# A change to a kernel

A Trainium2 kernel in Tile. Each change is traced through the code before it is run; then its result is given, and at the end why.

## The inputs

From the reference program:

~~~python
kernel_name = 'mk_prb_d1_jaxref_r4_a6d52a'
~~~

The reference program's inputs, by name, type and shape:

~~~text
L0_attn_x: float32 [1, 4096, 256]
L0_attn_Wq: float32 [256, 256]
L0_attn_bq: float32 [256]
L0_attn_Wk: float32 [256, 256]
L0_attn_bk: float32 [256]
L0_attn_Wv: float32 [256, 256]
L0_attn_bv: float32 [256]
L0_attn_Wo: float32 [256, 256]
L0_attn_bo: float32 [256]
L0_attn_gamma: float32 [256]
L0_attn_beta: float32 [256]
L0_attn_W1: float32 [256, 1024]
L0_attn_b1: float32 [1024]
L0_attn_W2: float32 [1024, 256]
L0_attn_b2: float32 [256]
L0_ffn_gate_w: float32 [8, 256]
L0_ffn_gate_b: float32 [8]
L0_ffn_up_w: float32 [8, 816, 256]
L0_ffn_up_b: float32 [8, 816]
L0_ffn_gp_w: float32 [8, 816, 256]
L0_ffn_gp_b: float32 [8, 816]
L0_ffn_down_w: float32 [8, 256, 816]
L0_ffn_down_b: float32 [8, 256]
~~~

## The kernel

This version passes the check below.

~~~python
from contextlib import ExitStack
import concourse.bass as bass
import concourse.tile as tile
from concourse import mybir
from concourse.masks import make_identity
from concourse._compat import with_exitstack
F32 = mybir.dt.float32
F16 = mybir.dt.float16
I32 = mybir.dt.int32
AF = mybir.ActivationFunctionType
ALU = mybir.AluOpType
AX = mybir.AxisListType
ET = mybir.EngineType
PSUM = bass.MemoryType.PSUM
P = 128
S = 4096
D = 256
DC = D // P
H = 8
DH = D // H
WIN = 64
F1 = 1024
FC1 = F1 // P
E = 8
FE = 816
FCE = -(-FE // P)
FP = FCE * P
NT = S // P
G = 512
NG = S // G
TG = G // P
B = 2 * P
TB = B // P
BLOCKS = (2 * S - E) // B + E
MOST = S // B
HALF = BLOCKS * TB
GW, UW, BW = 0, DC * FP, 2 * DC * FP
GU = BW + 2 * FCE
DN = FCE * D + D
HQ = 4
AHEAD = 3
EPS = 1e-5
MASKED = -1e30
LOWEST = -3e38
@with_exitstack
def block_kernel(ctx: ExitStack, tc: tile.TileContext, a: dict, out: bass.AP):
    nc = tc.nc
    right = tc.default_side
    left = bass.opposite_side(right)
    def pool(stack, name, side=left, bufs=1, **kw):
        return stack.enter_context(
            tc.tile_pool(name=name, bufs=bufs, side=side, reuse_waits="tile", **kw)
        )
    const = pool(ctx, "const")
    small = pool(ctx, "small", bufs=2)
    wexp = pool(ctx, "wexp", bufs=2)
    dram = ctx.enter_context(tc.tile_pool(name="dram", bufs=1, space=bass.MemoryType.DRAM))
    psm = ctx.enter_context(tc.tile_pool(name="psm", bufs=7, space=PSUM))
    pso = ctx.enter_context(tc.tile_pool(name="pso", bufs=1, space=PSUM))
    xnd = dram.tile([S, D], F32, tag="xnd", name="xnd")
    x1d = dram.tile([S, D], F32, tag="x1d", name="x1d")
    done = dram.tile([BLOCKS * B, D], F32, tag="done", name="done")
    def rows(table, at, n):
        return table[at * P : (at + n) * P, :].rearrange("(t p) d -> p t d", p=P)
    def bank(name):
        return psm.tile([P, G], F32, tag="bank", name=name)
    def halves(pb):
        return pb.rearrange("p (t n) -> p t n", t=2)
    ident = const.tile([P, P], F32, tag="ident", name="ident")
    make_identity(nc, ident)
    def column(name, n):
        t = const.tile([P, n], F32, tag=name, name=name)
        nc.scalar.dma_start(out=t, in_=a[name])
        return t
    def row(name, n=D, where=const, queue=nc.scalar):
        t = where.tile([P, n], F32, tag=name, name=name)
        queue.dma_start(out=t, in_=a[name].partition_broadcast(P))
        return t
    def matrix(where, name, n, chunks, queue=nc.scalar):
        t = where.tile([P, chunks, n], F32, tag=name, name=name)
        queue.dma_start(out=t, in_=a[name].rearrange("(c p) n -> p c n", p=P))
        return t
    gate_w = matrix(const, "gate_w", P // TG, DC)
    gate_b = row("gate_b", E)
    bq, bk = column("bq", DC), column("bk", DC)
    slot = [const.tile([P, NT], I32, tag=f"slot{k}", name=f"slot{k}") for k in range(2)]
    share = [const.tile([P, NT], F32, tag=f"share{k}", name=f"share{k}") for k in range(2)]
    expert = const.tile([P, BLOCKS], I32, tag="expert", name="expert")
    token = const.tile([P, HALF], I32, tag="token", name="token")
    mv2 = const.tile([P, NT, 2], F32, tag="mv2", name="mv2")
    def bcast(ap, n, at):
        shape = list(ap.shape)
        shape.insert(at, n)
        return ap.unsqueeze(at).to_broadcast(shape)
    def rstd_of(mv, n, name):
        ve = small.tile([P, n], F32, tag=f"ve{n}", name=f"ve_{name}")
        nc.vector.tensor_scalar(ve, mv[:, :, 1], EPS, None, ALU.add)
        y = small.tile([P, n], F32, tag=f"y{n}", name=f"y_{name}")
        nc.scalar.activation(y, ve, AF.Sqrt)
        nc.vector.reciprocal(y, y)
        t = small.tile([P, n], F32, tag=f"t{n}", name=f"t_{name}")
        nc.vector.tensor_tensor(t, y, y, ALU.mult)
        nc.vector.tensor_tensor(t, t, ve, ALU.mult)
        nc.vector.tensor_scalar(t, t, -0.5, 1.5, ALU.mult, ALU.add)
        r = small.tile([P, n], F32, tag=f"r{n}", name=f"r_{name}")
        nc.vector.tensor_tensor(r, y, t, ALU.mult)
        return r
    def moments(mv, x, name):
        st = small.tile([P, 6], F32, tag="st", name=f"st_{name}")
        nc.vector.bn_stats(st, x)
        nc.vector.bn_aggr(mv, st)
    order = ctx.enter_context(ExitStack())
    order.enter_context(tc.manual_schedule(engines={ET.PE}))
    def load_gu(b):
        e = nc.sync.value_load(expert[0:1, b : b + 1], min_val=0, max_val=E - 1)
        w = wexp.tile([P, GU], F32, tag="wg", name=f"wg{b}")
        nc.sync.dma_start(
            out=w, in_=a["gate_up"][bass.ds(e, 1), :, :].rearrange("e p n -> p (e n)")
        )
        return w
    def load_down(b):
        e = nc.sync.value_load(expert[0:1, b : b + 1], min_val=0, max_val=E - 1)
        w = wexp.tile([P, DN], F32, tag="wd", name=f"wd{b}")
        nc.sync.dma_start(out=w, in_=a["down"][bass.ds(e, 1), :, :].rearrange("e p n -> p (e n)"))
        return w
    att = ctx.enter_context(ExitStack())
    wqkv = pool(att, "wqkv", right)
    Wk, Wq = matrix(wqkv, "Wk", D, DC), matrix(wqkv, "Wq", D, DC)
    Wv, Wo = matrix(wqkv, "Wv", D, DC), matrix(wqkv, "Wo", D, DC)
    bv, bo = row("bv", where=wqkv), row("bo", where=wqkv)
    bqs = wqkv.tile([P, DC], F32, tag="bqs", name="bqs")
    nc.vector.tensor_scalar(bqs, bq, float(DH) ** -0.5, None, ALU.mult)
    xnT = wqkv.tile([P, DC, S + 2 * WIN], F32, tag="xnT", name="xnT")
    nc.gpsimd.memset(xnT[:, :, 0:WIN], 0.0)
    nc.gpsimd.memset(xnT[:, :, S + WIN :], 0.0)
    mask = wqkv.tile([P, 4, 2 * P], F32, tag="mask", name="mask")
    nc.gpsimd.memset(mask, 0.0)
    for kind in range(4):
        def keep(base, step, channel, m=mask[:, kind, :]):
            nc.gpsimd.affine_select(
                out=m,
                in_=m,
                compare_op=ALU.is_ge,
                fill=MASKED,
                base=base,
                pattern=[[step, 2 * P]],
                channel_multiplier=channel,
            )
        keep(0, 1, -1)
        keep(2 * WIN, -1, 1)
        if kind == 0:
            keep(-WIN, 1, 0)
        if kind == 3:
            keep(2 * P - WIN - 1, -1, 0)
    kv = pool(att, "kv", right)
    kts, qts, vts = {}, {}, {}
    def project(w, lo, n, name):
        for c in range(DC):
            pb = bank(f"{name}_{c}")
            for k in range(DC):
                nc.tensor.matmul(
                    pb[:, 0:n],
                    w[:, k, c * P : (c + 1) * P],
                    xnT[:, k, lo : lo + n],
                    start=(k == 0),
                    stop=(k == DC - 1),
                )
            yield c, pb
    def keys(g):
        n = G if g < NG else P
        if g < NG:
            kts[g] = kv.tile([P, DC, G + P], F32, tag="kt", name=f"kt{g}", bufs=AHEAD + 1)
        for c, pb in project(Wk, g * G, n, f"k{g}"):
            if g < NG:
                nc.scalar.activation(kts[g][:, c, 0:G], pb, AF.Identity, bias=bk[:, c : c + 1])
            if g > 0:
                nc.scalar.activation(
                    kts[g - 1][:, c, G:], pb[:, 0:P], AF.Identity, bias=bk[:, c : c + 1]
                )
    def queries(g, early):
        qts[g] = kv.tile([P, DC, G], F32, tag="qt", name=f"qt{g}", bufs=AHEAD)
        for c, pb in project(Wq, WIN + g * G, G, f"q{g}"):
            if early:
                nc.scalar.activation(
                    qts[g][:, c, :],
                    pb,
                    AF.Identity,
                    bias=bqs[:, c : c + 1],
                    scale=float(DH) ** -0.5,
                )
            else:
                nc.vector.tensor_scalar(
                    qts[g][:, c, :], pb, bq[:, c : c + 1], float(DH) ** -0.5, ALU.add, ALU.mult
                )
    def values(b, n):
        vt = kv.tile([P, n, D], F32, tag=f"vt{n}", name=f"vt{b}", bufs=8 if n == 2 else 1)
        pb = halves(bank(f"v{b}"))
        for t in range(n):
            for k in range(DC):
                nc.tensor.matmul(
                    pb[:, t, :],
                    xnT[:, k, (b + t) * P : (b + t + 1) * P],
                    Wv[:, k, :],
                    start=(k == 0),
                    stop=(k == DC - 1),
                )
        nc.vector.tensor_tensor(vt, pb[:, 0:n, :], bcast(bv, n, 1), ALU.add)
        for t in range(n):
            vts[b + t] = vt[:, t, :]
    with ExitStack() as early:
        route = pool(early, "route")
        def cube(name):
            return route.tile([P, NT, E], F32, tag=name, name=name)
        def col(name):
            return route.tile([P, NT], F32, tag=name, name=name)
        lg = cube("lg")
        with ExitStack() as ln:
            xin = pool(ln, "xin", bufs=3)
            mvs, xs, xns = {}, {}, {}
            def stats(g):
                xs[g] = xin.tile([P, TG, D], F32, tag="x", name=f"x{g}")
                nc.sync.dma_start(out=xs[g], in_=rows(a["x"], g * TG, TG))
                mvs[g] = small.tile([P, TG, 2], F32, tag="mv", name=f"mv{g}")
                for t in range(TG):
                    moments(mvs[g][:, t, :], xs[g][:, t, :], f"a{g}_{t}")
            def normal(g):
                r = rstd_of(mvs[g], TG, f"a{g}")
                shift = small.tile([P, TG], F32, tag="shift", name=f"shift{g}")
                nc.vector.scalar_tensor_tensor(
                    shift, mvs[g][:, :, 0], -1.0, r, ALU.mult, ALU.mult
                )
                xns[g] = xin.tile([P, TG, D], F32, tag="xn", name=f"xn{g}", bufs=2)
                for t in range(TG):
                    nc.scalar.activation(
                        xns[g][:, t, :],
                        xs[g][:, t, :],
                        AF.Identity,
                        bias=shift[:, t : t + 1],
                        scale=r[:, t : t + 1],
                    )
                nc.sync.dma_start(out=rows(xnd, g * TG, TG), in_=xns[g])
            def turn(g):
                for c in range(DC):
                    pt = bank(f"ptx{g}_{c}")
                    for t in range(TG):
                        nc.tensor.transpose(
                            pt[:, t * P : (t + 1) * P], xns[g][:, t, c * P : (c + 1) * P], ident
                        )
                    to = xnT[:, c, WIN + g * G : WIN + (g + 1) * G]
                    if c % 2:
                        nc.vector.tensor_copy(to, pt)
                    else:
                        nc.scalar.copy(to, pt)
            def logits(g):
                pl = bank(f"pl{g}")
                n = P // TG
                for c in range(DC):
                    for t in range(TG):
                        lo = WIN + g * G + t * P
                        nc.tensor.matmul(
                            pl[t * n : (t + 1) * n, 0:P],
                            gate_w[:, c, :],
                            xnT[:, c, lo : lo + P],
                            start=(c == 0),
                            stop=(c == DC - 1),
                        )
                lt = route.tile([P, P], F32, tag="lt", name=f"lt{g}", bufs=2)
                nc.vector.tensor_copy(lt, pl[:, 0:P])
                nc.tensor.transpose(pl[:, P : 2 * P], lt, ident)
                nc.vector.tensor_tensor(
                    lg[:, g * TG : (g + 1) * TG, :],
                    pl[:, P : 2 * P].rearrange("p (t n) -> p t n", t=TG)[:, :, 0:E],
                    bcast(gate_b, TG, 1),
                    ALU.add,
                )
            between = {
                2: lambda: keys(0),
                3: lambda: queries(0, True),
                4: lambda: (values(0, 1), values(1, 2), values(3, 2)),
                5: lambda: keys(1),
            }
            stats(0)
            for g in range(NG):
                if g + 1 < NG:
                    stats(g + 1)
                normal(g)
                turn(g)
                if g > 0:
                    logits(g - 1)
                between.get(g, lambda: None)()
            logits(NG - 1)
        queries(1, True)
        values(5, 2)
        values(7, 2)
        keys(2)
        idx = route.tile([P, NT, E], F32, tag="idx", name="idx")
        for e in range(E):
            nc.gpsimd.memset(idx[:, :, e : e + 1], float(e - E))
        def wide(t):
            return bcast(t, E, 2)
        m1 = col("m1")
        nc.vector.tensor_reduce(m1, lg, AX.X, ALU.max)
        sc = cube("sc")
        nc.vector.tensor_tensor(sc, lg, wide(m1), ALU.subtract)
        nc.scalar.activation(sc, sc, AF.Exp)
        def largest(name, values, most):
            hot = cube(name)
            nc.vector.tensor_tensor(hot, values, wide(most), ALU.is_equal)
            nc.vector.tensor_tensor(hot, hot, idx, ALU.mult)
            first = col(f"{name}i")
            nc.vector.tensor_reduce(first, hot, AX.X, ALU.min)
            nc.vector.tensor_tensor(hot, idx, wide(first), ALU.is_equal)
            return hot
        hot1 = largest("hot1", lg, m1)
        rest = cube("rest")
        nc.vector.scalar_tensor_tensor(rest, hot1, LOWEST, lg, ALU.mult, ALU.add)
        m2 = col("m2")
        nc.vector.tensor_reduce(m2, rest, AX.X, ALU.max)
        hot2 = largest("hot2", rest, m2)
        both = cube("both")
        nc.vector.tensor_tensor(both, hot1, hot2, ALU.add)
        PAD = NT // 2
        run = [
            route.tile([P, PAD + NT, E], F32, tag=f"run{k}", name=f"run{k}") for k in range(2)
        ]
        for k in range(2):
            nc.gpsimd.memset(run[k][:, 0:PAD, :], 0.0)
        nc.vector.tensor_copy(run[0][:, PAD:, :], both)
        step, at = 1, 0
        while step < NT:
            nc.vector.tensor_tensor(
                run[1 - at][:, PAD:, :],
                run[at][:, PAD:, :],
                run[at][:, PAD - step : PAD + NT - step, :],
                ALU.add,
            )
            step, at = 2 * step, 1 - at
        upto = run[at]
        below = route.tile([P, P], F32, tag="below", name="below")
        ones = route.tile([P, P], F32, tag="ones", name="ones")
        nc.gpsimd.memset(ones, 1.0)
        nc.gpsimd.memset(below, 1.0)
        nc.gpsimd.affine_select(
            out=below,
            in_=below,
            compare_op=ALU.is_gt,
            fill=0.0,
            base=0,
            pattern=[[1, P]],
            channel_multiplier=-1,
        )
        count = bank("count")
        for k, m in enumerate((below, ones)):
            nc.tensor.matmul(
                count[:, k * E : (k + 1) * E], m, upto[:, PAD + NT - 1, :], start=True, stop=True
            )
        queries(2, True)
        values(9, 2)
        values(11, 2)
        edge = route.tile([P, MOST], F32, tag="edge", name="edge")
        for k in range(MOST):
            nc.gpsimd.memset(edge[:, k : k + 1], float(k * B))
        counts = route.tile([P, 2, E], F32, tag="counts", name="counts")
        nc.vector.tensor_copy(counts, count[:, 0 : 2 * E].rearrange("p (k e) -> p k e", k=2))
        more = route.tile([P, E, MOST], F32, tag="more", name="more")
        nc.vector.tensor_tensor(
            more, bcast(counts[:, 1, :], MOST, 2), bcast(edge, E, 1), ALU.is_gt
        )
        ends = [route.tile([P, E + E], F32, tag=f"ends{k}", name=f"ends{k}") for k in range(2)]
        for k in range(2):
            nc.gpsimd.memset(ends[k][:, 0:E], 0.0)
        nc.vector.tensor_reduce(ends[0][:, E:], more, AX.X, ALU.add)
        step, at = 1, 0
        while step < E:
            nc.vector.tensor_tensor(
                ends[1 - at][:, E:],
                ends[at][:, E:],
                ends[at][:, E - step : 2 * E - step],
                ALU.add,
            )
            step, at = 2 * step, 1 - at
        end = ends[at]
        base = route.tile([P, E], F32, tag="base", name="base")
        nc.vector.scalar_tensor_tensor(
            base, end[:, E - 1 : 2 * E - 1], float(B), counts[:, 0, :], ALU.mult, ALU.add
        )
        place = cube("place")
        nc.vector.tensor_tensor(place, upto[:, PAD:, :], both, ALU.subtract)
        nc.vector.tensor_tensor(place, place, bcast(base, NT, 1), ALU.add)
        def counted(name, pattern, base, channel, shape):
            whole = route.tile([P] + shape, I32, tag=f"{name}_i", name=f"{name}_i")
            nc.gpsimd.iota(whole, pattern, base=base, channel_multiplier=channel)
            t = route.tile([P] + shape, F16, tag=name, name=name)
            nc.gpsimd.tensor_copy(t, whole)
            return t
        row_of = counted("row_of", [[1, P]], 0, 0, [P])
        col_of = counted("col_of", [[1, HALF]], 0, 0, [HALF])
        number = counted("number", [[P, NT]], -S // 2, 1, [NT])
        hots = pool(early, "hots", bufs=2)
        found = bank("found")
        QT = NT // 2
        for k, hot in enumerate((hot1, hot2)):
            at_k = cube("at")
            nc.vector.tensor_tensor(at_k, hot, place, ALU.mult)
            slot_f = col("slot_f")
            nc.vector.tensor_reduce(slot_f, at_k, AX.X, ALU.add)
            nc.vector.tensor_copy(slot[k], slot_f)
            part = route.tile([P, 2, NT], I32, tag="part", name=f"part{k}")
            nc.vector.tensor_scalar(part[:, 0, :], slot[k], P - 1, None, ALU.bitwise_and)
            nc.vector.tensor_scalar(part[:, 1, :], slot[k], 7, None, ALU.arith_shift_right)
            part_f = route.tile([P, 2, NT], F16, tag="part_f", name=f"part_f{k}")
            nc.vector.tensor_copy(part_f, part)
            for h in range(2):
                q = slice(h * QT, (h + 1) * QT)
                in_row = hots.tile([P, QT, P], F16, tag="in_row", name=f"in_row{k}_{h}")
                nc.vector.tensor_tensor(
                    in_row, bcast(row_of, QT, 1), bcast(part_f[:, 0, q], P, 2), ALU.is_equal
                )
                in_col = hots.tile([P, QT, HALF], F16, tag="in_col", name=f"in_col{k}_{h}")
                nc.vector.tensor_tensor(
                    in_col, bcast(col_of, QT, 1), bcast(part_f[:, 1, q], HALF, 2), ALU.is_equal
                )
                nc.vector.tensor_tensor(in_col, in_col, bcast(number[:, q], HALF, 2), ALU.mult)
                for i in range(QT):
                    nc.tensor.matmul(
                        found[:, 0:HALF],
                        in_row[:, i, :],
                        in_col[:, i, :],
                        start=(k == 0 and h == 0 and i == 0),
                        stop=(k == 1 and h == 1 and i == QT - 1),
                    )
        nc.vector.tensor_scalar(token, found[:, 0:HALF], float(S // 2), None, ALU.add)
        blocks = route.tile([P, BLOCKS], F32, tag="blocks", name="blocks")
        for k in range(BLOCKS):
            nc.gpsimd.memset(blocks[:, k : k + 1], float(k))
        ended = route.tile([P, BLOCKS, E - 1], F32, tag="ended", name="ended")
        nc.vector.tensor_tensor(
            ended, bcast(blocks, E - 1, 2), bcast(end[:, E : 2 * E - 1], BLOCKS, 1), ALU.is_ge
        )
        expert_f = route.tile([P, BLOCKS], F32, tag="expert_f", name="expert_f")
        nc.vector.tensor_reduce(expert_f, ended, AX.X, ALU.add)
        nc.vector.tensor_copy(expert, expert_f)
        gus = {b: load_gu(b) for b in range(2)}
        downs = {0: load_down(0)}
        z = col("z")
        nc.vector.tensor_reduce(z, sc, AX.X, ALU.add)
        nc.vector.reciprocal(z, z)
        nc.vector.tensor_tensor(sc, sc, wide(z), ALU.mult)
        nc.vector.tensor_tensor(rest, sc, both, ALU.mult)
        tot = col("tot")
        nc.vector.tensor_reduce(tot, rest, AX.X, ALU.add)
        nc.vector.tensor_scalar(tot, tot, 1e-20, None, ALU.add)
        nc.vector.reciprocal(tot, tot)
        nc.vector.tensor_tensor(sc, rest, wide(tot), ALU.mult)
        for k, hot in enumerate((hot1, hot2)):
            of_k = cube("of")
            nc.vector.tensor_tensor(of_k, hot, sc, ALU.mult)
            nc.vector.tensor_reduce(share[k], of_k, AX.X, ALU.add)
    he = pool(ctx, "he", bufs=2)
    sp = pool(att, "sp", right, bufs=2)
    def gather(b):
        x = he.tile([P, TB, D], F32, tag="xs", name=f"xs{b}", bufs=3)
        for t in range(TB):
            i = b * TB + t
            nc.gpsimd.indirect_dma_start(
                out=x[:, t, :],
                out_offset=None,
                in_=xnd,
                in_offset=bass.IndirectOffsetOnAxis(ap=token[:, i : i + 1], axis=0),
            )
        return x
    def turned(b, x):
        pt = halves(bank(f"pts{b}"))
        for c in range(DC):
            for t in range(TB):
                nc.tensor.transpose(
                    pt[:, c, t * P : (t + 1) * P], x[:, t, c * P : (c + 1) * P], ident
                )
        xT = he.tile([P, DC, B], F32, tag="xsT", name=f"xsT{b}")
        nc.vector.tensor_copy(xT, pt)
        return xT
    def glu(b, f, w, xT, hT):
        pb = halves(bank(f"gu{b}_{f}"))
        for k, at in enumerate((GW, UW)):
            for c in range(DC):
                lo = at + c * FP + f * P
                nc.tensor.matmul(
                    pb[:, k, :],
                    w[:, lo : lo + P],
                    xT[:, c, :],
                    start=(c == 0),
                    stop=(c == DC - 1),
                )
        gb, ub = BW + f, BW + FCE + f
        gs = he.tile([P, B], F32, tag="gs", name=f"gs{b}_{f}", bufs=3)
        nc.scalar.activation(gs, pb[:, 0, :], AF.Identity, bias=w[:, gb : gb + 1])
        nc.vector.scalar_tensor_tensor(
            hT[:, f, :], pb[:, 1, :], w[:, ub : ub + 1], gs, ALU.add, ALU.mult
        )
    def silu(hT, lo, hi):
        nc.scalar.activation(hT[:, lo:hi, :], hT[:, lo:hi, :], AF.Silu)
    def down(b, w, hT):
        pd = halves(bank(f"pe{b}"))
        for t in range(TB):
            for f in range(FCE):
                nc.tensor.matmul(
                    pd[:, t, :],
                    hT[:, f, t * P : (t + 1) * P],
                    w[:, f * D : (f + 1) * D],
                    start=(f == 0),
                    stop=(f == FCE - 1),
                )
        y = he.tile([P, TB, D], F32, tag="y", name=f"y{b}")
        nc.vector.tensor_tensor(y, pd, bcast(w[:, FCE * D :], TB, 1), ALU.add)
        nc.sync.dma_start(out=rows(done, b * TB, TB), in_=y)
    def scores(i, hq):
        g = i // TG
        ps = [halves(bank(f"ps{i}_{hq}_{hh}")) for hh in range(HQ)]
        for j in range(2):
            lo = (i + j) % TG * P
            for hh in range(HQ):
                r = slice(hh * DH, (hh + 1) * DH)
                nc.tensor.matmul(
                    ps[hh][:, j, :],
                    qts[g][r, hq, lo : lo + P],
                    kts[g][r, hq, lo : lo + 2 * P],
                    start=True,
                    stop=True,
                )
        kind = 0 if i == 0 else 2 if i == NT - 2 else 1
        pr = sp.tile([P, HQ, 2, 2 * P], F32, tag="pr", name=f"pr{i}_{hq}")
        nm = sp.tile([P, 2, HQ], F32, tag="nm", name=f"nm{i}_{hq}")
        sums = sp.tile([P, 2, HQ], F32, tag="sums", name=f"sums{i}_{hq}")
        for hh in range(HQ):
            for j in range(2):
                nc.vector.tensor_tensor_reduce(
                    out=pr[:, hh, j, :],
                    in0=ps[hh][:, j, :],
                    in1=mask[:, kind + j, :],
                    scale=-1.0,
                    scalar=-LOWEST,
                    op0=ALU.add,
                    op1=ALU.min,
                    accum_out=nm[:, j, hh : hh + 1],
                )
        return pr, nm, sums
    def exps(pr, nm, sums, lo, hi):
        for n in range(lo, hi):
            hh, j = n // 2, n % 2
            nc.scalar.activation(
                pr[:, hh, j, :],
                pr[:, hh, j, :],
                AF.Exp,
                bias=nm[:, j, hh : hh + 1],
                scale=-1.0,
                accum_out=sums[:, j, hh : hh + 1],
            )
    def scale(i, hq, pr, sums):
        rec = sp.tile([P, 2, HQ], F32, tag="rec", name=f"rec{i}_{hq}")
        nc.vector.reciprocal(rec, sums)
        for j in range(2):
            for hh in range(HQ):
                nc.vector.tensor_scalar(
                    pr[:, hh, j, :], pr[:, hh, j, :], rec[:, j, hh : hh + 1], None, ALU.mult
                )
    def flip(i, hq, j, pr):
        prT = []
        for k in range(2):
            pb = bank(f"pT{i}_{hq}_{j}{k}")
            for hh in range(HQ):
                nc.tensor.transpose(
                    pb[:, hh * P : (hh + 1) * P], pr[:, hh, j, k * P : (k + 1) * P], ident
                )
            t = sp.tile([P, G], F32, tag="prT", name=f"prT{i}_{hq}_{j}{k}", bufs=4)
            if k:
                nc.vector.tensor_copy(t, pb)
            else:
                nc.scalar.copy(t, pb)
            prT.append(t)
        return prT
    def weigh(i, hq, j, prT, po):
        for k in range(2):
            for hh in range(HQ):
                h = hq * HQ + hh
                nc.tensor.matmul(
                    po[hh * DH : (hh + 1) * DH, j, hq, :],
                    vts[i + j + k][:, h * DH : (h + 1) * DH],
                    prT[k][:, hh * P : (hh + 1) * P],
                    start=(k == 0),
                    stop=(k == 1),
                )
    def outputs(i, j, po):
        oT = sp.tile([P, DC, P], F32, tag="oT", name=f"oT{i + j}")
        nc.scalar.copy(oT, po[:, j, :, :])
        return oT
    def residual(i):
        res = sp.tile([P, 2, D], F32, tag="res", name=f"res{i}")
        nc.sync.dma_start(out=res, in_=rows(xnd, i, 2))
        nc.gpsimd.tensor_tensor(res, res, bcast(bo, 2, 1), ALU.add)
        return res
    def closing(i, oTs, res):
        pw = halves(bank(f"wo{i}"))
        for j in range(2):
            for c in range(DC):
                nc.tensor.matmul(
                    pw[:, j, :], oTs[j][:, c, :], Wo[:, c, :], start=(c == 0), stop=(c == DC - 1)
                )
        nc.vector.tensor_tensor(res, pw, res, ALU.add)
        for j in range(2):
            moments(mv2[:, i + j, :], res[:, j, :], f"b{i + j}")
        nc.sync.dma_start(out=rows(x1d, i, 2), in_=res)
    def second_norm(g):
        acc = accp.tile([P, TG, D], F32, tag="acc", name=f"acc{g}")
        nc.sync.dma_start(out=acc, in_=rows(a["x"], g * TG, TG))
        nc.gpsimd.tensor_tensor(acc, acc, bcast(b2, TG, 1), ALU.add)
        x2 = accp.tile([P, TG, D], F32, tag="x2", name=f"x2_{g}", bufs=2)
        nc.sync.dma_start(out=x2, in_=rows(x1d, g * TG, TG))
        for t in range(TG):
            i = g * TG + t
            nc.vector.tensor_scalar(
                x2[:, t, :],
                x2[:, t, :],
                mv2[:, i, 0:1],
                r2[:, i : i + 1],
                ALU.subtract,
                ALU.mult,
            )
        nc.vector.tensor_tensor(x2, x2, bcast(gamma, TG, 1), ALU.mult)
        nc.gpsimd.tensor_tensor(x2, x2, bcast(beta, TG, 1), ALU.add)
        nc.gpsimd.tensor_tensor(acc, acc, x2, ALU.add)
        return acc, x2
    def turned2(g, x2):
        x2T = hf.tile([P, DC, G], F32, tag="x2T", name=f"x2T{g}")
        for c in range(DC):
            pt = bank(f"pt2_{g}_{c}")
            for t in range(TG):
                nc.tensor.transpose(
                    pt[:, t * P : (t + 1) * P], x2[:, t, c * P : (c + 1) * P], ident
                )
            nc.vector.tensor_copy(x2T[:, c, :], pt)
        return x2T
    def hidden(g, x2T):
        hT = hf.tile([P, FC1, G], F32, tag="hf", name=f"hf{g}")
        for f in range(FC1):
            ph = bank(f"ph{g}_{f}")
            for c in range(DC):
                nc.tensor.matmul(
                    ph,
                    W1[:, c, f * P : (f + 1) * P],
                    x2T[:, c, :],
                    start=(c == 0),
                    stop=(c == DC - 1),
                )
            nc.scalar.activation(hT[:, f, :], ph, AF.Gelu, bias=b1[:, f : f + 1])
        return hT
    def second(g, acc, hT):
        for t in range(TG):
            i = g * TG + t
            for k in range(2):
                y = got.tile([P, D], F32, tag="got", name=f"got{i}_{k}")
                nc.gpsimd.indirect_dma_start(
                    out=y,
                    out_offset=None,
                    in_=done,
                    in_offset=bass.IndirectOffsetOnAxis(ap=slot[k][:, i : i + 1], axis=0),
                )
                nc.vector.scalar_tensor_tensor(
                    acc[:, t, :], y, share[k][:, i : i + 1], acc[:, t, :], ALU.mult, ALU.add
                )
        for t in range(0, TG, 2):
            pd = halves(bank(f"pd{g}_{t}"))
            for u in range(2):
                for f in range(FC1):
                    nc.tensor.matmul(
                        pd[:, u, :],
                        hT[:, f, (t + u) * P : (t + u + 1) * P],
                        W2[:, f, :],
                        start=(f == 0),
                        stop=(f == FC1 - 1),
                    )
            nc.vector.tensor_tensor(acc[:, t : t + 2, :], pd, acc[:, t : t + 2, :], ALU.add)
            nc.sync.dma_start(out=rows(out, g * TG + t, 2), in_=acc[:, t : t + 2, :])
    xs = {b: gather(b) for b in range(2)}
    res = {0: residual(0)}
    middle = ctx.enter_context(ExitStack())
    middle.enter_context(tc.manual_schedule(engines={ET.Activation, ET.DVE, ET.SP}))
    xT = {0: turned(0, xs[0])}
    hTs, pos, oTs = {}, {}, {}
    x2s = {}
    STEPS = NT
    for b in range(BLOCKS):
        i, hq = b // 2 * 2, b % 2
        attends = b < STEPS
        hTs[b] = he.tile([P, FCE, B], F32, tag="hT", name=f"hT{b}")
        def chunk(f):
            glu(b, f, gus[b], xT[b], hTs[b])
        if b + 2 < BLOCKS:
            xs[b + 2] = gather(b + 2)
        if attends:
            pr, nm, sums = scores(i, hq)
            exps(pr, nm, sums, 0, 3)
        chunk(0)
        if attends:
            exps(pr, nm, sums, 3, 6)
        chunk(1)
        if attends:
            exps(pr, nm, sums, 6, 8)
        if hq == 0 and i - 2 in res:
            closing(i - 2, oTs.pop(i - 2), res.pop(i - 2))
            if i < STEPS:
                res[i] = residual(i)
        if attends:
            scale(i, hq, pr, sums)
        if b == STEPS:
            att.close()
            wf = pool(ctx, "wf", right)
            hf = pool(ctx, "hf", right, bufs=2)
            accp = pool(ctx, "accp", right, bufs=3)
            got = pool(ctx, "got", right, bufs=8)
            W1 = matrix(wf, "W1", F1, DC, nc.sync)
            W2 = matrix(wf, "W2", D, FC1, nc.sync)
            b1 = wf.tile([P, FC1], F32, tag="b1", name="b1")
            nc.sync.dma_start(out=b1, in_=a["b1"])
            gamma, beta, b2 = (row(n, D, wf, nc.sync) for n in ("gamma", "beta", "b2"))
        if b == STEPS + 1:
            r2 = rstd_of(mv2, NT, "b")
            x2s[0] = second_norm(0)
        if b == STEPS + 3:
            x2s[1] = second_norm(1)
        if b > 0:
            down(b - 1, downs.pop(b - 1), hTs.pop(b - 1))
        if b + 1 < BLOCKS:
            downs[b + 1] = load_down(b + 1)
            xT[b + 1] = turned(b + 1, xs.pop(b + 1))
        g = b // TG
        if attends and g + AHEAD <= NG:
            ahead = g + AHEAD
            if b % TG == 0:
                keys(ahead)
            elif ahead < NG and b % TG == 1:
                values(ahead * TG + 1, 2)
            elif ahead < NG and b % TG == 2:
                values(ahead * TG + 3, 2)
            elif ahead < NG:
                queries(ahead, False)
        chunk(2)
        if attends:
            if hq == 0:
                pos[i] = pso.tile([P, 2, DC, P], F32, tag="po", name=f"po{i}")
            prT0 = flip(i, hq, 0, pr)
        chunk(3)
        silu(hTs[b], 0, 2)
        if attends:
            prT1 = flip(i, hq, 1, pr)
        chunk(4)
        if attends:
            weigh(i, hq, 0, prT0, pos[i])
        chunk(5)
        silu(hTs[b], 2, 4)
        if attends:
            weigh(i, hq, 1, prT1, pos[i])
            if hq == 1:
                oTs[i] = [outputs(i, j, pos[i]) for j in range(2)]
        chunk(6)
        silu(hTs[b], 4, FCE - 1)
        silu(hTs[b], FCE - 1, FCE)
        if b + 2 < BLOCKS:
            gus[b + 2] = load_gu(b + 2)
    middle.close()
    b = BLOCKS - 1
    x2T = turned2(0, x2s[0][1])
    down(b, downs.pop(b), hTs.pop(b))
    hf_before = None
    for g in range(NG):
        hT = hidden(g, x2T)
        if g + 1 < NG:
            x2T = turned2(g + 1, x2s[g + 1][1])
        if g > 0:
            second(g - 1, x2s.pop(g - 1)[0], hf_before)
        if g + 2 < NG:
            x2s[g + 2] = second_norm(g + 2)
        hf_before = hT
    second(NG - 1, x2s.pop(NG - 1)[0], hf_before)
def kernel(**inputs):
    import numpy as np
    import concourse.bacc as bacc
    from concourse.bass_utils import run_bass_kernel_spmd
    v = {k.replace("L0_attn_", "").replace("L0_ffn_", ""): np.asarray(x) for k, x in inputs.items()}
    def chunks(b, n):
        b = b.reshape(-1, n)
        b = np.pad(b, ((0, 0), (0, -n % P)))
        return b.reshape(-1, P).T
    def rows(m, n):
        m = np.pad(m, ((0, 0), (0, -m.shape[1] % P), (0, 0)))
        return m.reshape(E, -1, P, n).transpose(0, 2, 1, 3).reshape(E, P, -1)
    gate_up = np.concatenate(
        [
            rows(np.pad(v["gp_w"].transpose(0, 2, 1), ((0, 0), (0, 0), (0, FP - FE))), FP),
            rows(np.pad(v["up_w"].transpose(0, 2, 1), ((0, 0), (0, 0), (0, FP - FE))), FP),
            rows(v["gp_b"][:, :, None], 1),
            rows(v["up_b"][:, :, None], 1),
        ],
        axis=2,
    )
    down = np.concatenate(
        [
            rows(v["down_w"].transpose(0, 2, 1), D),
            np.broadcast_to(v["down_b"][:, None, :], (E, P, D)),
        ],
        axis=2,
    )
    laid = {
        "x": v["x"].reshape(S, D),
        "Wq": v["Wq"],
        "Wk": v["Wk"],
        "Wv": v["Wv"],
        "Wo": v["Wo"],
        "W1": v["W1"],
        "W2": v["W2"],
        "bq": chunks(v["bq"], D),
        "bk": chunks(v["bk"], D),
        "bv": v["bv"],
        "bo": v["bo"],
        "gamma": v["gamma"],
        "beta": v["beta"],
        "b1": chunks(v["b1"], F1),
        "b2": v["b2"],
        "gate_w": np.pad(v["gate_w"].T, ((0, 0), (0, P // TG - E))),
        "gate_b": v["gate_b"],
        "gate_up": gate_up,
        "down": down,
    }
    nc = bacc.Bacc("TRN2", target_bir_lowering=False, num_devices=1)
    arrays, args = {}, {}
    for name, x in laid.items():
        x = np.ascontiguousarray(x)
        arrays[f"in_{name}"] = x
        args[name] = nc.dram_tensor(
            f"in_{name}", x.shape, mybir.dt.from_np(x.dtype), kind="ExternalInput"
        ).ap()
    out = nc.dram_tensor("out_0", (S, D), F32, kind="ExternalOutput").ap()
    with tile.TileContext(nc) as tc:
        block_kernel(tc, args, out)
    r = run_bass_kernel_spmd(nc, [arrays], core_ids=[0])
    return r.results[0]["out_0"].reshape(1, S, D)
~~~

## The check

Each version is built for the chip and then run in the instruction-level simulator with its race detector on. The run must end, and the outputs must be finite and agree with the reference within bounds. A version can fail by a data race, a semaphore race, a deadlock, NaN or inf, wrong values, a read of memory that it has not written, or a refusal by the build. The simulator fills memory that was never written with NaN and refuses most reads of bytes that still belong to an earlier tile. Tile gives a tile its slot at its first write; tiles of one tag take their slots in the order in which the code first writes them, while other ready work may be reordered; a deadlock over slots is found when the kernel is built.

## Change 1, to the kernel above

~~~diff
--- before.py
+++ after.py
@@ -24,7 +24,10 @@
 E = 8
 FE = 816
 FCE = -(-FE // P)
-FP = FCE * P
+REM = FE % P
+REM_UP = P // 2
+FM = FE - REM
+FCM = FM // P
 NT = S // P
 G = 512
 NG = S // G
@@ -34,8 +37,8 @@
 BLOCKS = (2 * S - E) // B + E
 MOST = S // B
 HALF = BLOCKS * TB
-GW, UW, BW = 0, DC * FP, 2 * DC * FP
-GU = BW + 2 * FCE
+GW, UW, RW, BW = 0, DC * FM, 2 * DC * FM, 2 * DC * FM + DC * P
+GU = BW + 2 * FCM + 1
 DN = FCE * D + D
 HQ = 4
 AHEAD = 3
@@ -457,6 +460,9 @@
             nc.vector.tensor_tensor(of_k, hot, sc, ALU.mult)
             nc.vector.tensor_reduce(share[k], of_k, AX.X, ALU.add)
     he = pool(ctx, "he", bufs=2)
+    hTs = [he.tile([P, FCE, B], F32, tag=f"hT{k}", name=f"hT{k}", bufs=1) for k in range(2)]
+    for k in range(2):
+        nc.gpsimd.memset(hTs[k][:, FCM, :], 0.0)
     sp = pool(att, "sp", right, bufs=2)
     def gather(b):
         x = he.tile([P, TB, D], F32, tag="xs", name=f"xs{b}", bufs=3)
@@ -483,7 +489,7 @@
         pb = halves(bank(f"gu{b}_{f}"))
         for k, at in enumerate((GW, UW)):
             for c in range(DC):
-                lo = at + c * FP + f * P
+                lo = at + c * FM + f * P
                 nc.tensor.matmul(
                     pb[:, k, :],
                     w[:, lo : lo + P],
@@ -491,14 +497,27 @@
                     start=(c == 0),
                     stop=(c == DC - 1),
                 )
-        gb, ub = BW + f, BW + FCE + f
+        gb, ub = BW + f, BW + FCM + f
         gs = he.tile([P, B], F32, tag="gs", name=f"gs{b}_{f}", bufs=3)
         nc.scalar.activation(gs, pb[:, 0, :], AF.Identity, bias=w[:, gb : gb + 1])
         nc.vector.scalar_tensor_tensor(
             hT[:, f, :], pb[:, 1, :], w[:, ub : ub + 1], gs, ALU.add, ALU.mult
         )
-    def silu(hT, lo, hi):
-        nc.scalar.activation(hT[:, lo:hi, :], hT[:, lo:hi, :], AF.Silu)
+    def glu_rest(b, w, xT, hT):
+        pb = halves(bank(f"gr{b}"))
+        for c in range(DC):
+            lo = RW + c * P
+            nc.tensor.matmul(
+                pb[:, 0, :], w[:, lo : lo + P], xT[:, c, :], start=(c == 0), stop=(c == DC - 1)
+            )
+        g, u, at = slice(0, REM), slice(REM_UP, REM_UP + REM), BW + 2 * FCM
+        gs = he.tile([P, B], F32, tag="gs", name=f"gr{b}", bufs=3)
+        nc.scalar.activation(gs[u, :], pb[g, 0, :], AF.Identity, bias=w[g, at : at + 1])
+        nc.vector.scalar_tensor_tensor(
+            hT[u, FCM, :], pb[u, 0, :], w[u, at : at + 1], gs[u, :], ALU.add, ALU.mult
+        )
+    def silu(hT, lo, hi, on=slice(0, P)):
+        nc.scalar.activation(hT[on, lo:hi, :], hT[on, lo:hi, :], AF.Silu)
     def down(b, w, hT):
         pd = halves(bank(f"pe{b}"))
         for t in range(TB):
@@ -653,9 +672,9 @@
                 )
             nc.scalar.activation(hT[:, f, :], ph, AF.Gelu, bias=b1[:, f : f + 1])
         return hT
-    def second(g, acc, hT):
-        for t in range(TG):
-            i = g * TG + t
+    def picked(g):
+        ys = []
+        for i in range(g * TG, (g + 1) * TG):
             for k in range(2):
                 y = got.tile([P, D], F32, tag="got", name=f"got{i}_{k}")
                 nc.gpsimd.indirect_dma_start(
@@ -664,9 +683,16 @@
                     in_=done,
                     in_offset=bass.IndirectOffsetOnAxis(ap=slot[k][:, i : i + 1], axis=0),
                 )
-                nc.vector.scalar_tensor_tensor(
-                    acc[:, t, :], y, share[k][:, i : i + 1], acc[:, t, :], ALU.mult, ALU.add
-                )
+                ys.append(y)
+        return ys
+    def combined(g, acc, ys):
+        for n, y in enumerate(ys):
+            t, k = n // 2, n % 2
+            i = g * TG + t
+            nc.vector.scalar_tensor_tensor(
+                acc[:, t, :], y, share[k][:, i : i + 1], acc[:, t, :], ALU.mult, ALU.add
+            )
+    def second(g, acc, hT):
         for t in range(0, TG, 2):
             pd = halves(bank(f"pd{g}_{t}"))
             for u in range(2):
@@ -679,21 +705,23 @@
                         stop=(f == FC1 - 1),
                     )
             nc.vector.tensor_tensor(acc[:, t : t + 2, :], pd, acc[:, t : t + 2, :], ALU.add)
-            nc.sync.dma_start(out=rows(out, g * TG + t, 2), in_=acc[:, t : t + 2, :])
+            yield t
+    def store(g, t, n, acc):
+        nc.sync.dma_start(out=rows(out, g * TG + t, n), in_=acc[:, t : t + n, :])
     xs = {b: gather(b) for b in range(2)}
     res = {0: residual(0)}
     middle = ctx.enter_context(ExitStack())
     middle.enter_context(tc.manual_schedule(engines={ET.Activation, ET.DVE, ET.SP}))
     xT = {0: turned(0, xs[0])}
-    hTs, pos, oTs = {}, {}, {}
+    pos, oTs = {}, {}
     x2s = {}
     STEPS = NT
     for b in range(BLOCKS):
         i, hq = b // 2 * 2, b % 2
         attends = b < STEPS
-        hTs[b] = he.tile([P, FCE, B], F32, tag="hT", name=f"hT{b}")
+        hT = hTs[b % 2]
         def chunk(f):
-            glu(b, f, gus[b], xT[b], hTs[b])
+            glu(b, f, gus[b], xT[b], hT)
         if b + 2 < BLOCKS:
             xs[b + 2] = gather(b + 2)
         if attends:
@@ -715,7 +743,7 @@
             att.close()
             wf = pool(ctx, "wf", right)
             hf = pool(ctx, "hf", right, bufs=2)
-            accp = pool(ctx, "accp", right, bufs=3)
+            accp = pool(ctx, "accp", right, bufs=4)
             got = pool(ctx, "got", right, bufs=8)
             W1 = matrix(wf, "W1", F1, DC, nc.sync)
             W2 = matrix(wf, "W2", D, FC1, nc.sync)
@@ -728,7 +756,7 @@
         if b == STEPS + 3:
             x2s[1] = second_norm(1)
         if b > 0:
-            down(b - 1, downs.pop(b - 1), hTs.pop(b - 1))
+            down(b - 1, downs.pop(b - 1), hTs[(b - 1) % 2])
         if b + 1 < BLOCKS:
             downs[b + 1] = load_down(b + 1)
             xT[b + 1] = turned(b + 1, xs.pop(b + 1))
@@ -749,38 +777,43 @@
                 pos[i] = pso.tile([P, 2, DC, P], F32, tag="po", name=f"po{i}")
             prT0 = flip(i, hq, 0, pr)
         chunk(3)
-        silu(hTs[b], 0, 2)
+        silu(hT, 0, 2)
         if attends:
             prT1 = flip(i, hq, 1, pr)
         chunk(4)
+        chunk(5)
+        silu(hT, 2, 4)
+        glu_rest(b, gus[b], xT[b], hT)
+        silu(hT, 4, FCM)
+        silu(hT, FCM, FCE, slice(REM_UP, REM_UP + REM))
         if attends:
-            weigh(i, hq, 0, prT0, pos[i])
-        chunk(5)
-        silu(hTs[b], 2, 4)
-        if attends:
-            weigh(i, hq, 1, prT1, pos[i])
+            for j, prT in enumerate((prT0, prT1)):
+                weigh(i, hq, j, prT, pos[i])
             if hq == 1:
                 oTs[i] = [outputs(i, j, pos[i]) for j in range(2)]
-        chunk(6)
-        silu(hTs[b], 4, FCE - 1)
-        silu(hTs[b], FCE - 1, FCE)
         if b + 2 < BLOCKS:
             gus[b + 2] = load_gu(b + 2)
-    middle.close()
     b = BLOCKS - 1
     x2T = turned2(0, x2s[0][1])
-    down(b, downs.pop(b), hTs.pop(b))
-    hf_before = None
+    down(b, downs.pop(b), hTs[b % 2])
+    before = None
     for g in range(NG):
         hT = hidden(g, x2T)
         if g + 1 < NG:
             x2T = turned2(g + 1, x2s[g + 1][1])
-        if g > 0:
-            second(g - 1, x2s.pop(g - 1)[0], hf_before)
         if g + 2 < NG:
             x2s[g + 2] = second_norm(g + 2)
-        hf_before = hT
-    second(NG - 1, x2s.pop(NG - 1)[0], hf_before)
+        if g > 0:
+            acc = x2s.pop(g - 1)[0]
+            list(second(g - 1, acc, before))
+            combined(g - 1, acc, ys)
+            store(g - 1, 0, TG, acc)
+        before = hT
+        ys = picked(g)
+    acc = x2s.pop(NG - 1)[0]
+    combined(NG - 1, acc, ys)
+    for t in second(NG - 1, acc, before):
+        store(NG - 1, t, 2, acc)
 def kernel(**inputs):
     import numpy as np
     import concourse.bacc as bacc
@@ -793,18 +826,28 @@
     def rows(m, n):
         m = np.pad(m, ((0, 0), (0, -m.shape[1] % P), (0, 0)))
         return m.reshape(E, -1, P, n).transpose(0, 2, 1, 3).reshape(E, P, -1)
+    def rest(up, gate):
+        m = np.zeros((E, P, up.shape[-1]), np.float32)
+        m[:, REM_UP : REM_UP + REM] = up[:, FM:]
+        if gate is not None:
+            m[:, :REM] = gate[:, FM:]
+        return m
     gate_up = np.concatenate(
         [
-            rows(np.pad(v["gp_w"].transpose(0, 2, 1), ((0, 0), (0, 0), (0, FP - FE))), FP),
-            rows(np.pad(v["up_w"].transpose(0, 2, 1), ((0, 0), (0, 0), (0, FP - FE))), FP),
-            rows(v["gp_b"][:, :, None], 1),
-            rows(v["up_b"][:, :, None], 1),
+            rows(v["gp_w"][:, :FM].transpose(0, 2, 1), FM),
+            rows(v["up_w"][:, :FM].transpose(0, 2, 1), FM),
+            rows(rest(v["up_w"], v["gp_w"]).transpose(0, 2, 1), P),
+            rows(v["gp_b"][:, :FM, None], 1),
+            rows(v["up_b"][:, :FM, None], 1),
+            rest(v["up_b"][:, :, None], v["gp_b"][:, :, None]),
         ],
         axis=2,
     )
+    down = v["down_w"].transpose(0, 2, 1)
     down = np.concatenate(
         [
-            rows(v["down_w"].transpose(0, 2, 1), D),
+            rows(down[:, :FM], D),
+            rest(down, None),
             np.broadcast_to(v["down_b"][:, None, :], (E, P, D)),
         ],
         axis=2,
~~~

### Trace

1. The diff, in order.
- Constants: FP is dropped. REM = 816 % 128 = 48, REM_UP = 64, FM = 768, FCM = 6, while FCE stays 7. GW = 0, UW = 1536, RW = 3072, BW = 3328, GU = 3341. This touches tag `wg`.
- `hTs`: two fixed tiles, tags `hT0` and `hT1`, bufs=1, with chunk 6 zeroed by gpsimd.
- `glu`: stride FM, up-bias column at BW + FCM + f.
- `glu_rest`: one PSUM bank, one `gs` tile, partitions 0..47 and 64..111.
- `silu`: takes a partition slice.
- `second` is split into `picked` (tag `got`), `combined`, a generator `second`, and `store`.
- Main loop: `hT = hTs[b % 2]`, `acc` bufs 3 to 4, `chunk(6)` replaced by `glu_rest`, both `weigh` calls moved later.
- `middle.close()` is removed and the tail loop reordered.
- Host: new packing of `gate_up` and `down`.

2. Host widths. `rows(v["gp_w"][:, :FM].transpose(0, 2, 1), FM)` takes (8,256,768) to (8,128,1536), and up is the same. `rest(up_w, gp_w)` is (8,128,256), with gate rows in 0..47 and up rows in 64..111. Transposed, it becomes (8,256,128), then (8,128,256). The biases give 6 + 6 + 1. The sum 1536+1536+256+13 is 3341 = GU. In `down`, 6*256 + 256 + 256 = 2048 = DN, with chunk 6 at columns 1536..1791 and the bias at FCE*D = 1792. Both agree with the device reads.

3. Do the columns of `glu` land right? For f=5, c=1: lo = 0 + 768 + 640 = 1408, ending at 1536 = UW. For up: 1536+768+640 = 2944, ending at 3072 = RW. Rest: 3072 and 3200, ending at 3328 = BW. Gate biases are 3328..3333, up biases 3334..3339, and the rest column `at = BW + 2 * FCM` = 3340, the last one. Right.

4. `glu_rest` arithmetic. The stationary slice is 128 wide, so output partition m is column m of the rest block: gate in 0..47, up in 64..111. `nc.scalar.activation(gs[u, :], pb[g, 0, :], ..., bias=w[g, at : at + 1])` adds the gate bias stored on rows 0..47. The vector line uses up rows 64..111, up bias 64..111 and `gs` 64..111. The product lands in `hT[u, FCM, :]`, and `rest(down, None)` puts down rows 768..815 at partitions 64..111. Gate j, up j and down j line up. SiLU runs afterwards on (gate times up), as in the unchanged chunks.

5. Are the operands legal? ScalarE reads PSUM from partition 0 and writes SBUF from partition 64. Both starts are quadrant starts, and 48 rows from 64 end at 111. The Trainium skill (SBUF page) takes an operand's partitions from dim 0 of its own pattern, and each operand here has a plain dim 0. It does not state a rule tying the output's start to the input's, so some risk stays with the builder. The VectorE instruction has one PSUM tensor input and one SBUF tensor input, and its pointer scalar is at 64 too. The VectorE page's hang needs two SBUF tensor inputs in different quadrants, which is not met. Writes are 4-byte, the matmul output is 256 columns, and gpsimd sees only SBUF.

6. Who writes every byte of `hT[:, 6, :]` that `down` reads? `nc.gpsimd.memset(hTs[k][:, FCM, :], 0.0)` writes all 128 rows once per tile, and `glu_rest` rewrites only 64..111. Could rows 0..63 or 112..127 be changed later? `silu(hT, FCM, FCE, slice(REM_UP, REM_UP + REM))` is confined to 64..111, and `silu(hT, 4, FCM)` ends before chunk 6. They stay zero, and the weights there are zero too. Chunks 0..5 are written by `chunk(0)`..`chunk(5)` before any silu. SiLU coverage is 0-2, 2-4, 4-6, 6: each once, each after its producer.

7. Reuse of the fixed tiles. b=0 writes hT0. b=1 writes hT1 and, midway, `down(0)` reads hT0. b=2 `chunk(0)` rewrites hT0 after `down(0)` in program order, so Tile's WAR tracking holds it. b=20: tile 0, last read by `down(18)` in trip 19. b=38: tile 0, and `down(b, ..., hTs[b % 2])` reads tile 0. The vector write waits on PE reads emitted one trip earlier, so no cycle arises. `chunk` closes over `hT`, which is rebound before each trip and not rebound inside one.

8. `gs` tile: only rows 64..111 are written and only those are read. The names `gr{b}` occur both for a bank and for a `gs` tile. Is a repeated name refused? `mv2` is already both a `const` tile and `mv{g}` at g=2 in a build that succeeds, which shows that names may repeat across pools.

9. Moved `weigh`. prT0 and prT1 need 4 `prT` slots, bufs=4, and both flips already preceded the first weigh. Next trip's flip comes after both weighs on PE. In `po`, a quadrant hh gets k=0 start then k=1 stop for j=0 before j=1 starts, so no group is open when a start clears the bank × quadrant bits (PSUM page). `outputs` still follows both. The `gr` bank holds one group; ACT reads it, then DVE, which needs `gs` from that ACT instruction, so the two do not collide.

10. Slots and order in the tail, with ACT, DVE, SP and PE kept in program order.
- g=0: hidden(0), turned2(1), second_norm(2), picked(0). Live `acc`: 0, 1, 2.
- g=1: second_norm(3) makes acc 0..3, four slots against bufs=4, then second(0), combined(0), store(0).
- g=2: acc4 takes acc0's slot, whose store was issued in trip 1. Middle trips repeat this.
- g=7: no second_norm; second(6), combined(6), store(6), picked(7). After the loop, combined(7), then stores at t=0 and t=2.
- `got`: picked(g) makes 8 tiles, bufs=8, after combined(g-1) has read the former 8. `ys` is first read at g=1, bound by picked(0).
- `x2` bufs=2: x2_(g+2) needs x2_g free; its transposes were in trip g-1 and its add into acc earlier still.
- `hf` bufs=2: hf(g+1) needs second(g-1), emitted in trip g.
Every wait points backward in program order, so keeping the order cannot form a cycle.

11. Is the missing `middle.close()` harmful? `middle` was entered on `ctx`, so ctx closes it after `got`, `accp`, `hf` and `wf`. The stack for PE, `order`, already ends that way, and `att.close()` already released pools inside `middle`.

12. Values in the tail. `second` adds pd into `acc[:, t : t + 2, :]`, and `list(...)` runs it fully. `combined` uses t = n // 2, k = n % 2, matching the order of appends. `store(g - 1, 0, TG, acc)` writes 4 row tiles, and the final ones 2 and 2. `picked(0)` follows `down(38)`, whose DMA wrote the last of `done`; Tile tracks that DRAM tile. acc is only summed in another order, a rounding difference.

13. Space. While attention is live, right is about 129,200 bytes. Left is wexp 2*13,364 + 2*8,192 = 43,112, he 31,744, const and small about 3,600. The total is about 207,700 against about 212,800 usable, and `wg` gave back 2,056 bytes. In the tail, acc adds 4,096: wf 19,488 + hf 40,960 + accp 24,576 + got 8,192 = 93,216, below the attention side it replaces.

14. Weighing. No fault was found. The riskiest new access is the full-height read of `hT[:, 6, :]` by `down`, closed by the memset of `hTs[k][:, FCM, :]`. Second is the partition shift 0 to 64 on ScalarE, with aligned starts and matching host layout. Third is the four-deep `acc` rotation, which fits exactly. The forecast is a pass, with the remaining doubt on the shifted activation.

Verdict before the run: it passes the check (chance of passing: 88 in 100).

### Result

The version passed the check. It also gave the right result on a Trainium2 chip.

## Why change 1 passed

A near version deadlocked:

~~~text
DeadlockException: Deadlock detected!
Tile acc3_8830 (needed by I-8831, InstDMACopy from kernel.py::633) is waiting for a slot of tag 'acc' of pool 'accp' (bufs=3); all of that tag's slots are held by acc0_8044, acc1_8280, acc2_8740.
Tile got4_0_8887 (needed by I-8890, InstDMACopy from kernel.py::680) is waiting for a slot of tag 'got' of pool 'got' (bufs=8); all of that tag's slots are held by got0_0_8752, got0_1_8756, got1_0_8760, got1_1_8764, got2_0_8768, got2_1_8772, got3_0_8776, got3_1_8780.
If the tiles on a line above must be live at the same time, raise bufs= for their tag or give some of them another tag.
  line 885, in kernel: with tile.TileContext(nc) as tc:
~~~

From that version to this one:

~~~diff
--- before.py
+++ after.py
@@ -744,5 +744,5 @@
             wf = pool(ctx, "wf", right)
             hf = pool(ctx, "hf", right, bufs=2)
-            accp = pool(ctx, "accp", right, bufs=3)
+            accp = pool(ctx, "accp", right, bufs=4)
             got = pool(ctx, "got", right, bufs=8)
             W1 = matrix(wf, "W1", F1, DC, nc.sync)
~~~

The tightest place is the `acc` rotation in the reordered tail. Trip g=1 calls `second_norm(g + 2)`, which first writes acc3, before `list(second(g - 1, acc, before))`, `combined(g - 1, acc, ys)` and `store(g - 1, 0, TG, acc)` finish with acc0. acc0, acc1, acc2 and acc3 are therefore live together, and `accp = pool(ctx, "accp", right, bufs=4)` supplies exactly four slots.

The near version differs only in `bufs=3`. Its message says that acc3 waits while acc0, acc1 and acc2 hold every slot. With `middle.close()` gone, SP and DVE keep program order to the end. The acc3 load on `nc.sync` therefore stands before acc0's store, and `second_norm(3)`'s DVE work stands before `combined(0)`. The slot can never be freed. got4_0 waits likewise, likely as a consequence: got0_0 to got3_1 are freed only by `combined(0)`. In the kernel before the change, `bufs=3` sufficed because `second(g - 1, ...)`, store included, preceded `second_norm(g + 2)`.

The rule, from the code and the message: slots must cover a new tile and every older tile of its tag whose last use stands, in the kept order of its engine, behind the new tile's first write or behind work that needs the new tile.

The new chunk-6 read is covered separately: `memset(hTs[k][:, FCM, :], 0.0)` fills all rows, and later writes touch only 64..111, where `down` has its only nonzero weights.

The trace in hindsight. The forecast was right. Step 10 decided it: it counted acc 0..3 live at g=1 against four slots, and used the program order on SP and DVE, as the near version's message confirms.

Step 6 is false where it says chunks 0..5 are written "before any silu". `silu(hT, 0, 2)` comes after `chunk(3)` and before `chunk(4)` and `chunk(5)`. What holds is that each chunk is written before its own silu.

The column counts in steps 2 and 3 and the byte sums in step 13 recount the same. Step 5 left open the ScalarE shift from partition 0 to 64. The build and the correct result on the chip settle it for this instruction, 48 rows at aligned starts.

To carry over. When a rotating tile's next allocation moves ahead of the last use of an older one, on engines kept in program order, count the tiles of that tag live at the first overlapping trip and compare with `bufs`.
